# A change to a kernel

A Trainium2 kernel in Tile. Each change is traced through the code before it is run; then its result is given, and at the end why.

## The inputs

From the reference program:

~~~python
kernel_name = 'mk_adj_ffn_d2_adj_256_29ed36'
~~~

The reference program's inputs, by name, type and shape:

~~~text
x: float32 [2708, 256]
adj: int32 [2708, 2708]
L0_gnn_Wq: float32 [256, 256]
L0_gnn_bq: float32 [256]
L0_gnn_Wk: float32 [256, 256]
L0_gnn_bk: float32 [256]
L0_gnn_Wv: float32 [256, 256]
L0_gnn_bv: float32 [256]
L0_ffn_Wr: float32 [256, 8]
L0_ffn_br: float32 [8]
L0_ffn_ln_g: float32 [8, 256]
L0_ffn_ln_b: float32 [8, 256]
L0_ffn_W1: float32 [8, 256, 1024]
L0_ffn_b1: float32 [8, 1024]
L0_ffn_W2: float32 [8, 1024, 256]
L0_ffn_b2: float32 [8, 256]
L1_gnn_W_fc: float32 [256, 256]
L1_gnn_b_fc: float32 [256]
L1_gnn_w_att: float32 [512]
L1_gnn_b_att: float32 []
L1_ffn_gate_w: float32 [256, 8]
L1_ffn_gate_b: float32 [8]
L1_ffn_W1: float32 [8, 256, 512]
L1_ffn_b1: float32 [8, 512]
L1_ffn_W2: float32 [8, 512, 256]
L1_ffn_b2: float32 [8, 256]
~~~

## The kernel

This version passes the check below. Parts that the changes do not touch are left out, as marked.

~~~python
from contextlib import ExitStack
from functools import partial
import concourse.bass as bass
import concourse.tile as tile
from concourse import mybir
from concourse.masks import make_identity
from concourse._compat import with_exitstack
F32 = mybir.dt.float32
I32 = mybir.dt.int32
FP8 = mybir.dt.float8e4
U32 = mybir.dt.uint32
BF16 = mybir.dt.bfloat16
AF = mybir.ActivationFunctionType
ALU = mybir.AluOpType
AX = mybir.AxisListType
PSUM = bass.MemoryType.PSUM
P = 128
N = 2708
D = 256
DC = D // P
E = 8
BN = 512
EPS = 1e-5
NT = (N + P - 1) // P
ROWS = [min(P, N - t * P) for t in range(NT)]
BLOCKS = [
# ... lines 27 to 29 left out
GROUP = 4
BIG = 32768.0
LAG = 2
LAG1 = 3
GROUPS = [6, 6, 4, 3, 3]
FULL_AFTER = {16: 24}
SURE = -(-2 * N // P)
CAP = (NT + 1) * P
SLOTS = (2 * N - E) // P + E
RING = 4
OFTEN = (46, 48)
AHEAD = 3
DROW = D + 2
FAR = 1 << 20
IDLE = E * CAP
@with_exitstack
def adj_ffn_kernel(ctx: ExitStack, tc: tile.TileContext, a: dict, out: bass.AP):
    nc = tc.nc
    const = ctx.enter_context(tc.tile_pool(name="const", bufs=1))
    small = ctx.enter_context(tc.tile_pool(name="small", bufs=4))
    rows = ctx.enter_context(tc.tile_pool(name="rows", bufs=3))
    routing = ctx.enter_context(tc.tile_pool(name="routing", bufs=4))
    dram = ctx.enter_context(tc.tile_pool(name="dram", bufs=1, space=bass.MemoryType.DRAM))
    misc = ctx.enter_context(tc.tile_pool(name="misc", bufs=2, space=PSUM))
    ctx.enter_context(tc.manual_schedule(engines={mybir.EngineType.SP}))
    ident = const.tile([P, P], F32, name="ident")
    make_identity(nc, ident)
    minus_half = const.tile([P, 2], F32, name="minus_half")
    nc.gpsimd.memset(minus_half, -0.5)
    minus_big = const.tile([P, P], BF16, name="minus_big")
    nc.vector.tensor_scalar(minus_big, ident, -BIG, None, ALU.mult)
    ones = const.tile([P, P], BF16, name="ones")
    nc.gpsimd.memset(ones, 1.0)
    before = const.tile([P, P], BF16, name="before")
    nc.gpsimd.affine_select(
        before, ones, pattern=[[1, P]], base=0, channel_multiplier=-1,
        compare_op=ALU.is_gt, fill=0.0,
    )
    once_twice = const.tile([P, 2, 2], F32, name="once_twice")
    for i, value in enumerate((1.0, 1.0 + EPS, EPS, EPS * EPS)):
        nc.gpsimd.memset(once_twice[:, i // 2, i % 2 : i % 2 + 1], value)
    ints = const.tile([P, 1 + E], I32, name="ints")
    part = const.tile([P, 1], F32, name="part")
    nc.gpsimd.iota(ints[:, :1], pattern=[[0, 1]], base=0, channel_multiplier=1)
    nc.vector.tensor_copy(part, ints[:, :1])
    unit = const.tile([P, E], F32, name="unit")
    nc.gpsimd.memset(unit, 1.0)
    expert_ids = const.tile([P, E], F32, name="expert_ids")
    nc.gpsimd.iota(ints[:, 1 : 1 + E], pattern=[[1, E]], base=0, channel_multiplier=0)
    nc.vector.tensor_copy(expert_ids, ints[:, 1 : 1 + E])
    whole_i = const.tile([P, NT + 1], I32, name="whole_i")
    whole = const.tile([P, NT + 1], F32, name="whole")
    nc.gpsimd.iota(whole_i, pattern=[[P, NT + 1]], base=0, channel_multiplier=0)
    nc.vector.tensor_copy(whole, whole_i)
    regions = const.tile([P, E], F32, name="regions")
    nc.vector.tensor_scalar(regions, expert_ids, float(CAP), None, ALU.mult)
    token = const.tile([P, NT], I32, name="token")
    nc.gpsimd.iota(token, pattern=[[P, NT]], base=0, channel_multiplier=1)
    nobody = const.tile([P, DROW], F32, name="nobody")
    nc.vector.memset(nobody, 0.0)
    nobody_i = const.tile([P, 1], I32, name="nobody_i")
    nc.gpsimd.iota(nobody_i, pattern=[[0, 1]], base=N, channel_multiplier=1)
    nc.vector.tensor_copy(nobody.bitcast(I32)[:, D : D + 1], nobody_i)
    def load_bcast(name, n, c0=0):
        t = const.tile([P, n], F32, name=f"{name}_b")
        nc.gpsimd.dma_start(t, a[name][c0 : c0 + n].partition_broadcast(P))
        return t
    bq = const.tile([P, DC], F32, name="bq")
    nc.gpsimd.dma_start(bq, a["L0_gnn_bq"])
    bv_b = load_bcast("L0_gnn_bv", D)
    br_b = load_bcast("L0_ffn_br", E)
    gb_b = load_bcast("L1_ffn_gate_b", E)
    bfc_b = load_bcast("L1_gnn_b_fc", D)
    wdst_b = load_bcast("L1_gnn_w_att", D, D)
    def load_dmajor(pool, name, n, eng=None):
        t = pool.tile([P, DC, n], F32, name=f"{name}_w")
        (eng or nc.sync).dma_start(t, a[name].rearrange("(c p) n -> p c n", p=P))
        return t
    wr = load_dmajor(const, "L0_ffn_Wr", E, nc.gpsimd)
    wg = load_dmajor(const, "L1_ffn_gate_w", E, nc.gpsimd)
    wfc = const.tile([P, DC, D + 1], F32, name="wfc")
    nc.gpsimd.dma_start(wfc[:, :, :D], a["L1_gnn_W_fc"].rearrange("(c p) n -> p c n", p=P))
    for c in range(DC):
        junk = small.tile([P, D], F32, name="junk", bufs=1)
        nc.vector.scalar_tensor_tensor(
            junk, wfc[:, c, :D], 1.0, wdst_b,
            op0=ALU.mult, op1=ALU.mult, accum_out=wfc[:, c, D : D + 1],
        )
    def norm_stats(src, r):
        st = small.tile([P, 6], F32, name="ln_st")
        mv = small.tile([P, 2], F32, name="ln_mv")
        rs = small.tile([P, 2, 2], F32, name="ln_rs")
        nc.vector.bn_stats(st[:r], src)
        nc.vector.bn_aggr(mv[:r], st[:r])
        nc.vector.scalar_tensor_tensor(
            rs[:r, 0], once_twice[:r, 0], mv[:r, 1:2], once_twice[:r, 1],
            op0=ALU.mult, op1=ALU.add,
        )
        nc.gpsimd.tensor_tensor(rs[:r, 1], rs[:r, 0], minus_half[:r], ALU.pow)
        return mv[:r, 0:1], rs[:r, 1, 0:1], rs[:r, 1, 1:2]
    def normed(dst, src, mean, factor):
        nc.vector.tensor_scalar(dst, src, mean, factor, op0=ALU.subtract, op1=ALU.mult)
    def to_columns(dst, src, r):
        tp = misc.tile([P, GROUP, P], F32, name="misc")
        for c in range(DC):
            nc.tensor.transpose(tp[:, c, :r], src[:, c * P : (c + 1) * P], ident[:r, :r])
        nc.scalar.copy(dst, tp[:, :DC, :r])
    def all_sum(pool, sums, w, name):
        spread = pool.tile([P, DC, P], F32, name="spread")
        nc.vector.tensor_copy(spread, sums.unsqueeze(2).to_broadcast([P, DC, P]))
        ps = misc.tile([P, GROUP, P], F32, name="misc").rearrange("p g n -> p (g n)")
        for c in range(DC):
            nc.tensor.matmul(
                ps[:, :D], spread[:, c, :], w[:, c, :D], start=(c == 0), stop=(c == DC - 1)
            )
        total = const.tile([P, D], F32, name=name)
        nc.vector.tensor_copy(total, ps[:, :D])
        return total
    def over_sum(raw, r, total):
        z = small.tile([P, 3], F32, name="z")
        nc.vector.tensor_scalar(z[:r, 0:1], raw[:r, D : D + 1], 0.0, None, ALU.is_equal)
        nc.vector.scalar_tensor_tensor(
            z[:r, 1:2], z[:r, 0:1], float(N), raw[:r, D : D + 1], op0=ALU.mult, op1=ALU.add
        )
        nc.vector.reciprocal(z[:r, 2:3], z[:r, 1:2])
        nc.vector.scalar_tensor_tensor(
            raw[:r, :D], total[:r], z[:r, 0:1], raw[:r, :D], op0=ALU.mult, op1=ALU.add
        )
        return z[:r, 2:3]
    class Line:
        def __init__(self, gap):
            self.gap, self.waiting, self.running, self.since = gap, [], [], gap
        def add(self, steps):
            self.waiting.append(steps)
        def step(self):
            self.since += 1
            if self.waiting and self.since >= self.gap:
                self.running.append(self.waiting.pop(0))
                self.since = 0
            self.running = [s for s in self.running if next(s, self) is not self]
        def busy(self):
            return bool(self.waiting or self.running)
        def finish(self):
            while self.busy():
                self.step()
    def layer0_attention(line):
        with ExitStack() as scope, ExitStack() as until_last:
            last = len(BLOCKS) - 1
            pool = scope.enter_context(tc.tile_pool(name="att0", bufs=1))
            wide = until_last.enter_context(tc.tile_pool(name="wide0", bufs=2, side="right"))
            ps_acc = scope.enter_context(tc.tile_pool(name="acc0", bufs=4, space=PSUM))
            ps_s = scope.enter_context(tc.tile_pool(name="s0", bufs=2, space=PSUM))
            xnT = pool.tile([P, DC, N], F32, name="xnT")
            v = pool.tile([P, NT, D + 1], F32, name="v")
            nc.gpsimd.memset(v[:, :, D : D + 1], 1.0)
            aT = wide.tile([P, DC, D], F32, name="aT", bufs=1)
            cq = wide.tile([P, DC], F32, name="cq", bufs=1)
            def of_block(b, name, shape, dtype, bufs=None):
                if b < last:
                    return wide.tile(shape, dtype, name=name, bufs=bufs)
                return pool.tile(shape, dtype, name=f"{name}_last", bufs=bufs)
            xin = {}
            def load_x(t):
                xin[t] = rows.tile([P, D], F32, name="xin", bufs=9)
                nc.sync.dma_start(xin[t][: ROWS[t]], a["x"][t * P : t * P + ROWS[t], :])
            def load_mask(b, i, into):
                q = N // 4
                for j, t in enumerate(BLOCKS[b][2]):
                    r = ROWS[t]
                    adj = wide.tile([P, q], I32, name="adj", bufs=4)
                    nc.sync.dma_start(
                        adj[:r], a["adj"][t * P : t * P + r, i * q : (i + 1) * q]
                    )
                    nc.vector.tensor_scalar(
                        into[:r, j, i * q : (i + 1) * q], adj[:r], 0, None, ALU.is_le,
                        saturate=False,
                    )
                    yield
            def mask_of(b):
                n = len(BLOCKS[b][2])
                apart = of_block(b, "apart", [P, n, N], FP8)
                for j, t in enumerate(BLOCKS[b][2]):
                    if ROWS[t] < P:
                        nc.gpsimd.memset(apart[:, j, :], 0.0)
                return apart
            def norm(t):
                r, src = ROWS[t], xin.pop(t)
                mean, factor, _ = norm_stats(src[:r], r)
                xn = rows.tile([P, D], F32, name="xn", bufs=4)
                normed(xn[:r], src[:r], mean, factor)
                return xn
            def prepare(t, xn):
                r = ROWS[t]
                to_columns(xnT[:, :, t * P : t * P + r], xn[:r], r)
                ps = misc.tile([P, GROUP, P], F32, name="misc").rearrange("p g n -> p (g n)")
                for c in range(DC):
                    nc.tensor.matmul(
                        ps[:r, :D], xnT[:, c, t * P : t * P + r], wv[:, c, :],
                        start=(c == 0), stop=(c == DC - 1),
                    )
                nc.scalar.copy(v[:r, t, :D], ps[:r, :D])
            with tc.tile_pool(name="fold", bufs=1, side="right") as fold:
                wq = load_dmajor(fold, "L0_gnn_Wq", D)
                wk = load_dmajor(fold, "L0_gnn_Wk", D)
                load_x(0)
                load_x(1)
                wv = load_dmajor(wide, "L0_gnn_Wv", D)
                for t in range(2, 6):
                    load_x(t)
                first = [norm(t) for t in range(4)]
                flat = []
                for w in (wq, wk):
                    f = fold.tile([P, DC, D], F32, name=f"flat{len(flat)}")
                    for o in range(DC):
                        tp = misc.tile([P, GROUP, P], F32, name="misc")
                        for c in range(DC):
                            nc.tensor.transpose(tp[:, c, :], w[:, c, o * P : (o + 1) * P], ident)
                        nc.scalar.copy(f[:, o, :].rearrange("p (c n) -> p c n", c=DC), tp[:, :DC, :])
                    flat.append(f)
                for j in range(DC):
                    ps = ps_s.tile([P, BN], F32, name="s")
# ... lines 251 to 256 left out
                for d in range(DC):
                    ps = ps_s.tile([P, BN], F32, name="s")
# ... lines 259 to 264 left out
            def queries(b):
                b0, nb, _ = BLOCKS[b]
                g = of_block(b, "g", [P, DC, nb], F32)
                for d in range(DC):
                    ps = misc.tile([P, GROUP, P], F32, name="misc").rearrange("p g n -> p (g n)")
                    for c in range(DC):
                        nc.tensor.matmul(
                            ps[:, :nb], aT[:, c, d * P : (d + 1) * P], xnT[:, c, b0 : b0 + nb],
                            start=(c == 0), stop=(c == DC - 1),
                        )
                    nc.scalar.activation(
                        g[:, d, :nb], ps[:, :nb], AF.Identity, bias=cq[:, d : d + 1]
                    )
                return g
            def scores(b, k, g, apart, mT):
                b0, nb, ts_ = BLOCKS[b]
                kr, k0 = ROWS[k], k * P
                ps = ps_s.tile([P, BN], F32, name="s")
# ... lines 283 to 300 left out
            def attend(b, k, p, accs):
                kr = ROWS[k]
                for j, t in enumerate(BLOCKS[b][2]):
                    r = ROWS[t]
                    nc.tensor.matmul(
                        accs[j][:r], p[:kr, j * P : j * P + r], v[:kr, k, :],
                        start=(k == 0), stop=(k == NT - 1),
                    )
            def finish(t, raw, total):
                r, xr = ROWS[t], xin.pop(t)
                rinv = over_sum(raw, r, total)
                nc.vector.scalar_tensor_tensor(
                    raw[:r, :D], raw[:r, :D], rinv, bv_b[:r], op0=ALU.mult, op1=ALU.add
                )
                neg = rows.tile([P, D], F32, name="neg", bufs=2)
                nc.vector.tensor_scalar(neg[:r], raw[:r, :D], 0.0, None, ALU.min)
                nc.scalar.activation(neg[:r], neg[:r], AF.Exp)
                yield
                nc.vector.scalar_tensor_tensor(
                    neg[:r], neg[:r], -1.0, raw[:r, :D], op0=ALU.add, op1=ALU.max
                )
                x1 = rows.tile([P, D], F32, name="x1")
                nc.vector.tensor_add(x1[:r], neg[:r], xr[:r])
                yield from experts0.route(t, x1)
            def evict(b, accs, total):
                for j, t in enumerate(BLOCKS[b][2]):
                    raw = rows.tile([P, D + 1], F32, name="raw", bufs=6)
                    (nc.scalar.copy if j % 2 else nc.vector.tensor_copy)(
                        raw[: ROWS[t]], accs[j][: ROWS[t]]
                    )
                    line.add(finish(t, raw, total))
            apart = mask_of(0)
            for t in range(4):
                prepare(t, first[t])
            for _ in load_mask(0, 0, apart):
                pass
            g = queries(0)
            late, total, accs = [], None, None
            for b, (b0, nb, ts_) in enumerate(BLOCKS):
                mT = of_block(b, "mT", [P, NT, nb], FP8)
                nc.gpsimd.memset(mT[:, NT - 1, :], 0.0)
                later_mask = iter(())
                if b + 1 < len(BLOCKS):
                    apart_next = mask_of(b + 1)
                    later_mask = (x for i in range(4) for x in load_mask(b + 1, i, apart_next))
                for k in range(NT):
                    if b == 0:
                        if k + 6 < NT:
                            load_x(k + 6)
                        if k % 5 == 0 and k < 15:
                            for _ in load_mask(0, k // 5 + 1, apart):
                                pass
                        if k + 4 < NT:
                            prepare(k + 4, norm(k + 4))
                    j = k - (2 if b == last else NT - 1 - GROUP)
                    if 0 <= j < len(ts_):
                        load_x(ts_[j])
                    late.append((b, k, scores(b, k, g, apart, mT)))
                    if len(late) > LAG:
                        b_, k_, p = late.pop(0)
                        if k_ == 0:
                            accs = [
                                ps_acc.tile([P, D + 1], F32, name="acc") for _ in BLOCKS[b_][2]
# ... lines 364 to 367 left out
                    if b == 0 and k == NT - 1:
                        sums = wide.tile([P, DC], F32, name="sums", bufs=1)
# ... lines 370 to 391 left out
    def layer1_attention(mTs, line):
        with ExitStack() as scope:
            pool = scope.enter_context(tc.tile_pool(name="att1", bufs=2))
            ps_acc = scope.enter_context(tc.tile_pool(name="acc1", bufs=6, space=PSUM))
            parts = pool.tile([P, NT, 3, D + 1], BF16, name="parts", bufs=1)
            nc.gpsimd.memset(parts[:, NT - 1], 0.0)
            sums_of = pool.tile([P, DC, NT], F32, name="sums_of", bufs=1)
            x2s = {}
            def load_x2(t):
                x2s[t] = rows.tile([P, D], F32, name="xin", bufs=9)
                nc.sync.dma_start(x2s[t][: ROWS[t]], xd0[t * P : t * P + ROWS[t], :])
            def normed_rows(t):
                r = ROWS[t]
                load_x2(t)
                x2 = x2s.pop(t)
                mean, factor, _ = norm_stats(x2[:r], r)
                xn = rows.tile([P, D], F32, name="xn", bufs=4)
                normed(xn[:r], x2[:r], mean, factor)
                return xn
            def columns(t, xn):
                r = ROWS[t]
                xT = pool.tile([P, DC, P], F32, name="xT")
                to_columns(xT[:, :, :r], xn[:r], r)
                nc.vector.tensor_reduce(sums_of[:, :, t], xT[:, :, :r], AX.X, ALU.add)
                return xT
            def values(t, xT):
                r = ROWS[t]
                ps = misc.tile([P, GROUP, P], F32, name="misc").rearrange("p g n -> p (g n)")
# ... lines 420 to 424 left out
                e = pool.tile([P, D + 1], F32, name="e", bufs=3)
# ... lines 426 to 428 left out
                rest = pool.tile([P, D + 1], F32, name="rest", bufs=3)
# ... lines 430 to 435 left out
            def attend(ts_, k, accs):
                for t, acc in zip(ts_, accs):
                    r, mT, q0 = ROWS[t], mTs[t // GROUP], t % GROUP * P
                    for i in range(3):
                        nc.tensor.matmul(
                            acc[:r], mT[:, k, q0 : q0 + r], parts[:, k, i],
                            start=(k == 0 and i == 0), stop=(k == NT - 1 and i == 2),
                        )
            def finish(t, raw, total):
                r, x2 = ROWS[t], x2s.pop(t)
                rinv = over_sum(raw, r, total)
                yield
                nc.vector.tensor_add(x2[:r], x2[:r], bfc_b[:r])
                x3 = rows.tile([P, D], F32, name="x1")
                nc.vector.scalar_tensor_tensor(
                    x3[:r], raw[:r, :D], rinv, x2[:r], op0=ALU.mult, op1=ALU.add
                )
                yield from experts1.route(t, x3)
            def evict(ts_, accs, total):
                for j, (t, acc) in enumerate(zip(ts_, accs)):
                    raw = rows.tile([P, D + 1], F32, name="raw", bufs=6)
                    (nc.scalar.copy if j % 2 else nc.vector.tensor_copy)(
                        raw[: ROWS[t]], acc[: ROWS[t]]
                    )
                    line.add(finish(t, raw, total))
# ... lines 461 to 463 left out
            for g, wide in enumerate(GROUPS):
                ts_ = list(range(g0, g0 + wide))
                accs = [ps_acc.tile([P, D + 1], F32, name="acc") for _ in ts_]
                line.gap = NT // wide
                for k in range(NT + (LAG1 if g == 0 else 0)):
                    if g == 0:
                        if k + 2 < NT:
                            ahead.append(normed_rows(k + 2))
                        if k < NT:
                            now = cols
# ... lines 474 to 476 left out
                        if k >= LAG1:
                            attend(ts_, k - LAG1, accs)
                    else:
                        attend(ts_, k, accs)
                        line.step()
                    j = k - (NT - 1 - wide if wide > GROUP else NT // 2)
                    if 0 <= j < wide:
                        load_x2(ts_[j])
                    if g > 0:
                        if not experts1.begun and experts1.routed >= experts1.early:
                            experts1.begin()
                if g == 0:
                    sums = pool.tile([P, DC], F32, name="sums", bufs=1)
                    nc.vector.tensor_reduce(sums, sums_of, AX.X, ALU.add)
                    total = all_sum(pool, sums, wfc, "total1")
                evict(ts_, accs, total)
                g0 += wide
    def pack_weights(name, hidden, own_norm):
        hc = hidden // P
        w2 = DC * hidden
        b2 = w2 + hc * D
        b1 = b2 + D
        ln = b1 + hc
        row = ln + (2 * DC if own_norm else 0)
        packed = dram.tile([E * P, row], F32, name=f"{name}_packed")
        def pack(e):
            to = packed[e * P : (e + 1) * P, :]
            nc.sync.dma_start(
                to[:, :w2].rearrange("p (c h) -> p c h", c=DC),
                a[f"{name}_W1"][e].rearrange("(c p) h -> p c h", p=P),
            )
            nc.sync.dma_start(
                to[:, w2:b2].rearrange("p (f d) -> p f d", f=hc),
                a[f"{name}_W2"][e].rearrange("(f p) d -> p f d", p=P),
            )
            nc.sync.dma_start(to[:, b2:b1], a[f"{name}_b2"][e].partition_broadcast(P))
            nc.sync.dma_start(to[:, b1:ln], a[f"{name}_b1"][:, e, :])
            if own_norm:
                with nc.allow_non_contiguous_dma(reason="a few small vectors"):
                    nc.sync.dma_start(to[:, ln : ln + DC], a[f"{name}_ln_g"][:, :, e])
                    nc.sync.dma_start(to[:, ln + DC : row], a[f"{name}_ln_b"][:, :, e])
        background.extend(partial(pack, e) for e in range(E))
        return packed, hc, w2, b2, b1, ln, row
    class Experts:
        def __init__(self, layer, hidden, packed_weights, w_gate, gate_bias, own_norm, xd, disp, early):
            self.hidden, self.packed_weights, self.own_norm = hidden, packed_weights, own_norm
            self.w_gate, self.gate_bias, self.xd, self.disp = w_gate, gate_bias, xd, disp
            self.seen = const.tile([P, E], BF16, name=f"seen{layer}")
            nc.vector.memset(self.seen, 0.0)
            self.routed, self.begun = 0, False
            self.written = []
            self.groups = [f"written{layer}", f"late{layer}", f"apart{layer}", f"after{layer}"]
            self.early = early
            n = FULL_AFTER[early]
            runs = [(0, 0, n // RING), (n, 0, -(-(SURE - n) // RING))]
            self.number = const.tile([P, SLOTS, 2], F32, name=f"number{layer}")
            number_i = const.tile([P, SLOTS], I32, name=f"number_i{layer}")
            for s0, c0, size in runs:
                nc.gpsimd.iota(
                    number_i[:, s0 : s0 + size * RING], pattern=[[1, size], [size, RING]], base=c0,
                    channel_multiplier=0,
                )
            s0 = n + runs[1][2] * RING
            nc.gpsimd.iota(
                number_i[:, s0:], pattern=[[1, SLOTS - s0]], base=s0 - n, channel_multiplier=0
            )
            nc.vector.tensor_copy(self.number[:, :, 0], number_i)
            nc.vector.tensor_scalar(
                self.number[:, :, 1], self.number[:, :, 0], float(P), None, ALU.mult
            )
        def other_rows(self, start, late=True):
            groups = [self.groups[0]] if late else []
            if self.begun:
                groups.append(self.groups[1])
            for group in groups:
                tc.declare_no_dep(start.ins, group=group, reason="other rows of disp")
                tc.add_to_no_dep_group(group, start.ins)
            if late:
                self.written.append(start.ins)
        def beside_early(self, start):
            if self.begun:
                tc.declare_no_dep(start.ins, group=self.groups[2], reason="other rows of xd")
                tc.add_to_no_dep_group(self.groups[3], start.ins)
        def behind_written(self, start):
            for ins in self.written:
                tc.add_manual_dep(
                    start.ins, ins.name,
                    mybir.DependencyInfo(
                        mybir.DependencyClass.Sync, mybir.DependencyReason.DATA
                    ),
                    reason="rows of disp",
                )
            self.written = []
        def route(self, t, x):
            own_norm, xd, disp, seen = self.own_norm, self.xd, self.disp, self.seen
            w_gate, gate_bias = self.w_gate, self.gate_bias
            r = ROWS[t]
            rows2 = [routing.tile([P, DROW], F32, name=f"row{j}") for j in range(2)]
            mean, once, twice = norm_stats(x[:r], r)
            yield
            self.beside_early(nc.sync.dma_start(xd[t * P : t * P + r, :], x[:r]))
            if own_norm:
                xt = rows.tile([P, D], F32, name="xn", bufs=4)[:r]
                normed(xt, x[:r], mean, once)
                normed(rows2[0][:r, :D], x[:r], mean, twice)
            else:
                xt = rows2[0][:r, :D]
                normed(xt, x[:r], mean, once)
            nc.gpsimd.tensor_copy(
                rows2[0].bitcast(I32)[:r, D : D + 1], token[:r, t : t + 1]
            )
            nc.vector.tensor_copy(rows2[1][:r, : D + 1], rows2[0][:r, : D + 1])
            yield
            gT = routing.tile([P, DC, P], F32, name="gT", bufs=2)
            to_columns(gT[:, :, :r], xt, r)
            yield
            ps = misc.tile([P, GROUP, P], F32, name="misc").rearrange("p g n -> p (g n)")
# ... lines 594 to 598 left out
            lg = small.tile([P, E], F32, name="lg")
            nc.vector.tensor_add(lg[:r], ps[:r, :E], gate_bias[:r])
            best = small.tile([P, E], F32, name="best")
            which = small.tile([P, E], U32, name="which")
# ... lines 603 to 605 left out
            p = small.tile([P, E], F32, name="p")
            den = small.tile([P, 2], F32, name="den")
            nc.vector.tensor_scalar(p[:r], best[:r], best[:r, 0:1], None, ALU.subtract)
            nc.scalar.activation(p[:r, :k], p[:r, :k], AF.Exp, accum_out=den[:r, 0:1])
            hot = small.tile([P, 2, E], F32, name="hot")
# ... lines 611 to 614 left out
            sel = small.tile([P, E], BF16, name="sel")
# ... lines 616 to 620 left out
            ps = misc.tile([P, GROUP, P], F32, name="misc").rearrange("p g n -> p (g n)")
# ... lines 622 to 628 left out
            at = small.tile([P, E], F32, name="at")
# ... lines 630 to 634 left out
            to = small.tile([P, 2], I32, name="to")
            with nc.allow_low_precision("whole numbers below 2**24"):
                nc.vector.tensor_reduce(to[:r], hot[:r], AX.X, ALU.add)
            for j in range(2):
                self.other_rows(
                    nc.gpsimd.indirect_dma_start(
                        disp[:], bass.IndirectOffsetOnAxis(ap=to[:r, j : j + 1], axis=0),
                        rows2[j][:r], None,
                    )
                )
            self.routed += 1
        def place(self, s0, s1):
            one, number, disp = self.one, self.number, self.disp
            all_chunks = s0 > 0
            ps = misc.tile([P, GROUP, P], F32, name="misc").rearrange("p g n -> p (g n)")
            nc.tensor.matmul(ps[:, :E], ones, self.seen, start=True, stop=True)
            n_e = one.tile([P, E], F32, name=f"n_e{s0}")
            nc.vector.tensor_copy(n_e, ps[:, :E])
            if all_chunks:
                end = one.tile([P, E], I32, name="end")
                nc.vector.tensor_add(end, n_e, regions)
                for e in range(E):
                    at = nc.values_load(
                        end[0:1, e : e + 1], min_val=e * CAP, max_val=e * CAP + N,
                        engines=(mybir.EngineType.SP,),
                        skip_runtime_bounds_check_because="an expert has at most N tokens",
                    )
                    self.other_rows(nc.sync.dma_start(disp[bass.ds(at, P), :], nobody))
            tab = one.tile([P, NT, E], F32, name="tab")
            nc.vector.tensor_tensor(
                tab, n_e.unsqueeze(1).to_broadcast([P, NT, E]),
                whole[:, 1 - all_chunks : NT + 1 - all_chunks].unsqueeze(2).to_broadcast([P, NT, E]),
                ALU.is_gt if all_chunks else ALU.is_ge,
            )
            chunks = one.tile([P, E], F32, name=f"chunks{s0}")
            nc.vector.tensor_reduce(chunks, tab.rearrange("p t e -> p e t"), AX.X, ALU.add)
            if all_chunks:
                nc.vector.tensor_sub(chunks, chunks, self.taken)
            last = one.tile([P, E], F32, name=f"last{s0}")
            first = one.tile([P, E], F32, name=f"first{s0}")
            nc.vector.tensor_tensor_scan(last, unit, chunks, 0.0, op0=ALU.mult, op1=ALU.add)
            nc.vector.tensor_sub(first, last, chunks)
            offset = one.tile([P, E], F32, name=f"offset{s0}")
            change = one.tile([P, E - 1], F32, name=f"change{s0}")
# ... lines 679 to 685 left out
            passed = one.tile([P, n, E], F32, name=f"passed{s0}")
            nc.vector.tensor_tensor(
                passed, number[:, s0:s1, 0].unsqueeze(2).to_broadcast([P, n, E]),
                last.unsqueeze(1).to_broadcast([P, n, E]), ALU.is_ge,
            )
            nc.vector.tensor_reduce(self.expert[:, s0:s1], passed, AX.X, ALU.add)
            row = one.tile([P, n], F32, name=f"row{s0}")
            if all_chunks:
                some = one.tile([P, n], F32, name="some")
                nc.vector.tensor_scalar(
                    some, passed[:, :, E - 1], -1.0, 1.0, op0=ALU.mult, op1=ALU.add
                )
            nc.vector.tensor_mul(
                passed[:, :, : E - 1], passed[:, :, : E - 1],
                change.unsqueeze(1).to_broadcast([P, n, E - 1]),
            )
            nc.vector.tensor_reduce(row, passed[:, :, : E - 1], AX.X, ALU.add)
            nc.vector.scalar_tensor_tensor(
                row, row, offset[:, 0:1], number[:, s0:s1, 1], op0=ALU.add, op1=ALU.add
            )
            if all_chunks:
                self.used = one.tile([P, 1], I32, name="used")
                nc.vector.tensor_scalar(self.used, last[:, E - 1 : E], float(s0), None, ALU.add)
                nc.vector.scalar_tensor_tensor(
                    row, row, -float(IDLE), some, op0=ALU.add, op1=ALU.mult
                )
                nc.vector.tensor_scalar(
                    self.token_row[:, s0:s1], row, float(IDLE), None, ALU.add
                )
            else:
                nc.vector.tensor_copy(self.token_row[:, s0:s1], row)
                self.taken = one.tile([P, E], F32, name="taken")
                nc.vector.tensor_scalar(last, last, float(n), None, ALU.min)
                nc.vector.tensor_scalar(first, first, float(n), None, ALU.min)
                nc.vector.tensor_sub(self.taken, last, first)
            same = one.tile([P, SLOTS], F32, name=f"same{s0}")
            r0 = max(s0, RING)
            if s0 < RING:
                nc.vector.memset(same[:, :RING], 0.0)
            nc.vector.tensor_tensor(
                same[:, r0:s1], self.expert[:, r0:s1], self.expert[:, r0 - RING : s1 - RING],
                ALU.is_equal,
            )
            weights = one.tile([P, n], F32, name=f"weights{s0}")
            nc.vector.tensor_scalar(
                weights, self.expert[:, s0:s1], float(P), part[:, 0:1], op0=ALU.mult, op1=ALU.add
            )
            nc.vector.scalar_tensor_tensor(
                self.weight_row[:, s0:s1], same[:, s0:s1], float(FAR), weights,
                op0=ALU.mult, op1=ALU.add,
            )
        def begin(self):
            assert self.routed >= self.early
            self.begun = True
            self.scope = ExitStack()
            self.one = self.scope.enter_context(
                tc.tile_pool(name=f"ffn{self.hidden}", bufs=1, side="right")
            )
            self.expert = self.one.tile([P, SLOTS], F32, name="expert")
            self.token_row = self.one.tile([P, SLOTS], I32, name="token_row")
            self.weight_row = self.one.tile([P, SLOTS], I32, name="weight_row")
            self.place(0, FULL_AFTER[self.early])
            row = self.packed_weights[-1]
            self.ring = [self.one.tile([P, row], F32, name=f"ring{i}") for i in range(RING)]
            rows_ = [self.fetch_rows(s) for s in range(AHEAD)]
            self.fetched = [(self.fetch_weights(s), rows_[s]) for s in range(AHEAD)]
        def fetch_weights(self, s):
            w, packed = self.ring[s % RING], self.packed_weights[0]
            nc.gpsimd.indirect_dma_start(
                w, None, packed[:],
                bass.IndirectOffsetOnAxis(ap=self.weight_row[:, s : s + 1], axis=0),
                bounds_check=E * P - 1, oob_is_err=False,
            )
            return w
        def fetch_rows(self, s):
            disp = self.disp
            xg = self.one.tile([P, DROW], F32, name="xg", bufs=RING + 2)
# ... lines 763 to 773 left out
        def run(self, line):
            with (
                self.scope,
                tc.tile_pool(name="ffn2", bufs=2, side="right") as two,
                tc.tile_pool(name="ps_mm", bufs=2, space=PSUM) as ps_mm,
                tc.tile_pool(name="ps_tp", bufs=2, space=PSUM) as ps_tp,
                tc.tile_pool(name="ps_acc", bufs=2, space=PSUM) as ps_acc,
            ):
                self.slots(two, ps_mm, ps_tp, ps_acc, line)
        def slots(self, two, ps_mm, ps_tp, ps_acc, line):
            hidden, own_norm, xd = self.hidden, self.own_norm, self.xd
            _, hc, w2, b2, b1, ln, row = self.packed_weights
            def up(w, xg):
                tp = ps_tp.tile([P, GROUP, P], F32, name="tp")
                for c in range(DC):
                    nc.tensor.transpose(tp[:, c, :], xg[:, c * P : (c + 1) * P], ident)
                xe = two.tile([P, DC, P], F32, name="xe")
# ... lines 791 to 799 left out
                bias2 = two.tile([P, D], F32, name="bias2")
                nc.vector.tensor_copy(bias2, w[:, b2:b1])
                hT = two.tile([P, hc, P], F32, name="hT")
                for g in range(0, hc, GROUP):
                    ps = ps_mm.tile([P, GROUP, P], F32, name="mm")
# ... lines 805 to 819 left out
            def down(s, w, xg, hT, bias2, then):
                ps = ps_acc.tile([P, D], F32, name="acc")
# ... lines 822 to 826 left out
                then()
                y = two.tile([P, D], F32, name="y", bufs=3)
                nc.vector.tensor_add(y, ps, bias2)
                nc.vector.tensor_scalar(y, y, xg[:, D + 1 : D + 2], None, ALU.mult)
                start = nc.gpsimd.indirect_dma_start(
                    xd[:],
                    bass.IndirectOffsetOnAxis(ap=xg.bitcast(I32)[:, D : D + 1], axis=0),
                    y, None, compute_op=ALU.add,
                )
                if s < FULL_AFTER[self.early]:
                    tc.declare_no_dep(start.ins, group=self.groups[3], reason="other rows of xd")
                    tc.add_to_no_dep_group(self.groups[2], start.ins)
            n = FULL_AFTER[self.early]
            line.gap = 1
            placed, behind = False, None
            def slot(s):
                nonlocal placed, behind
                w, xg = self.fetched[s]
                hT, bias2 = up(w, xg)
                line.step()
                def fetch():
                    if s + AHEAD < SLOTS and s + AHEAD == len(self.fetched):
                        self.fetched.append((self.fetch_weights(s + AHEAD), self.fetch_rows(s + AHEAD)))
# ... lines 850 to 859 left out
                if s % 5 == 4 and background:
                    background.pop(0)()
            def in_a_row(s0, s1):
                nonlocal behind
                for s in range(s0, s1):
                    slot(s)
                down(*behind, lambda: None)
                behind = None
            in_a_row(0, OFTEN[0])
            used = nc.values_load(
                self.used[0:1, 0:1], min_val=SURE, max_val=SLOTS,
                skip_runtime_bounds_check_because="a sum of rounded-up parts",
            )
            with tc.If(used > OFTEN[0]):
                in_a_row(OFTEN[0], OFTEN[1])
                with tc.If(used > OFTEN[1]):
                    in_a_row(OFTEN[1], SLOTS)
    background = []
    xd0 = dram.tile([N + P, D], F32, name="xd0")
    xd1 = dram.tile([N + P, D], F32, name="xd1")
    disps = [dram.tile([E * CAP + P, DROW], F32, name=f"disp{i}") for i in range(2)]
    for disp in disps:
        background.append(partial(nc.sync.dma_start, disp[IDLE:, :], nobody))
    packed0 = pack_weights("L0_ffn", 1024, True)
    packed1 = pack_weights("L1_ffn", 512, False)
    experts0 = Experts(0, 1024, packed0, wr, br_b, True, xd0, disps[0], 16)
    experts1 = Experts(1, 512, packed1, wg, gb_b, False, xd1, disps[1], 16)
    for xd in (xd0, xd1):
        background.append(partial(nc.sync.dma_start, xd[N:, :], nobody[:, :D]))
    neighbours = [
        dram.tile([P, NT, nb], FP8, name=f"neighbours{b}") for b, (_, nb, _) in enumerate(BLOCKS)
# ... lines 891 to 893 left out
    with tc.tile_pool(name="mask", bufs=1) as mp:
        mTs = [
            mp.tile([P, NT, nb], FP8, name=f"mT{b}") for b, (_, nb, _) in enumerate(BLOCKS)
        ]
        background.extend(
            partial(nc.sync.dma_start, mTs[b], neighbours[b][:]) for b in range(len(BLOCKS))
        )
# ... lines 901 to 918 left out
def kernel(**inputs):
# ... lines 920 to 923 left out
    for name, v in _laid_out(inputs).items():
        arrays[f"in_{name}_dram"] = v
        aps[name] = nc.dram_tensor(
            f"in_{name}_dram", v.shape, mybir.dt.from_np(v.dtype), kind="ExternalInput"
        ).ap()
    out = nc.dram_tensor("out_0_dram", (N, D), F32, kind="ExternalOutput").ap()
# ... lines 930 to 934 left out
~~~

## The check

Each version is built for the chip and then run in the instruction-level simulator with its race detector on. The run must end, and the outputs must be finite and agree with the reference within bounds. A version can fail by a data race, a semaphore race, a deadlock, NaN or inf, wrong values, a read of memory that it has not written, or a refusal by the build. The simulator fills memory that was never written with NaN and refuses most reads of bytes that still belong to an earlier tile. Tile gives a tile its slot at its first write; tiles of one tag take their slots in the order in which the code first writes them, while other ready work may be reordered; a deadlock over slots is found when the kernel is built. The race detector takes semaphore waits and drains, with what follows from them, as order. Queue order serves between TensorE's matmuls and transposes, except in the row-tile case below; on another engine it does not order a compute instruction's write after an earlier compute instruction's read, whatever the distance. It also counts as data races, when nothing orders them, two engines on one PSUM bank and 32-partition quadrant, reads included; two matmuls from different row tiles of one tiling mode into one bank and quadrant; and two Pool instructions in which different Q7 cores both read or both write the same 16 partitions, the cores being counted from each operand's start partition. A wait on an engine's compute instruction covers its earlier compute instructions. Most reads of SBUF or PSUM bytes last written under another tensor's name are refused, padding included.

## Change 1, to the kernel above

~~~diff
--- before.py
+++ after.py
@@ -31,7 +31,7 @@
 BIG = 32768.0
 LAG = 2
 LAG1 = 3
-GROUPS = [6, 6, 4, 3, 3]
+GROUPS = [6, 6, 5, 3, 2]
 FULL_AFTER = {16: 24}
 SURE = -(-2 * N // P)
 CAP = (NT + 1) * P
@@ -69,9 +69,11 @@
     for i, value in enumerate((1.0, 1.0 + EPS, EPS, EPS * EPS)):
         nc.gpsimd.memset(once_twice[:, i // 2, i % 2 : i % 2 + 1], value)
     ints = const.tile([P, 1 + E], I32, name="ints")
-    part = const.tile([P, 1], F32, name="part")
+    part = const.tile([P, 3], F32, name="part")
     nc.gpsimd.iota(ints[:, :1], pattern=[[0, 1]], base=0, channel_multiplier=1)
-    nc.vector.tensor_copy(part, ints[:, :1])
+    nc.vector.tensor_copy(part[:, 0:1], ints[:, :1])
+    nc.vector.tensor_scalar(part[:, 1:2], part[:, 0:1], -1.0, -float(N), op0=ALU.mult, op1=ALU.add)
+    nc.vector.tensor_scalar(part[:, 2:3], part[:, 0:1], float(N), None, ALU.add)
     unit = const.tile([P, E], F32, name="unit")
     nc.gpsimd.memset(unit, 1.0)
     expert_ids = const.tile([P, E], F32, name="expert_ids")
@@ -90,9 +92,12 @@
     nobody_i = const.tile([P, 1], I32, name="nobody_i")
     nc.gpsimd.iota(nobody_i, pattern=[[0, 1]], base=N, channel_multiplier=1)
     nc.vector.tensor_copy(nobody.bitcast(I32)[:, D : D + 1], nobody_i)
+    constants = []
     def load_bcast(name, n, c0=0):
         t = const.tile([P, n], F32, name=f"{name}_b")
-        nc.gpsimd.dma_start(t, a[name][c0 : c0 + n].partition_broadcast(P))
+        constants.append(
+            partial(nc.gpsimd.dma_start, t, a[name][c0 : c0 + n].partition_broadcast(P))
+        )
         return t
     bq = const.tile([P, DC], F32, name="bq")
     nc.gpsimd.dma_start(bq, a["L0_gnn_bq"])
@@ -101,20 +106,24 @@
     gb_b = load_bcast("L1_ffn_gate_b", E)
     bfc_b = load_bcast("L1_gnn_b_fc", D)
     wdst_b = load_bcast("L1_gnn_w_att", D, D)
-    def load_dmajor(pool, name, n, eng=None):
+    def load_dmajor(pool, name, n):
         t = pool.tile([P, DC, n], F32, name=f"{name}_w")
-        (eng or nc.sync).dma_start(t, a[name].rearrange("(c p) n -> p c n", p=P))
+        nc.sync.dma_start(t, a[name].rearrange("(c p) n -> p c n", p=P))
         return t
-    wr = load_dmajor(const, "L0_ffn_Wr", E, nc.gpsimd)
-    wg = load_dmajor(const, "L1_ffn_gate_w", E, nc.gpsimd)
+    wr = const.tile([P, DC, E], F32, name="wr")
+    wg = const.tile([P, DC, E], F32, name="wg")
     wfc = const.tile([P, DC, D + 1], F32, name="wfc")
-    nc.gpsimd.dma_start(wfc[:, :, :D], a["L1_gnn_W_fc"].rearrange("(c p) n -> p c n", p=P))
-    for c in range(DC):
-        junk = small.tile([P, D], F32, name="junk", bufs=1)
-        nc.vector.scalar_tensor_tensor(
-            junk, wfc[:, c, :D], 1.0, wdst_b,
-            op0=ALU.mult, op1=ALU.mult, accum_out=wfc[:, c, D : D + 1],
+    for to, name in ((wr, "L0_ffn_Wr"), (wg, "L1_ffn_gate_w"), (wfc[:, :, :D], "L1_gnn_W_fc")):
+        constants.append(
+            partial(nc.gpsimd.dma_start, to, a[name].rearrange("(c p) n -> p c n", p=P))
         )
+    def dst_column():
+        for c in range(DC):
+            junk = small.tile([P, D], F32, name="junk", bufs=1)
+            nc.vector.scalar_tensor_tensor(
+                junk, wfc[:, c, :D], 1.0, wdst_b,
+                op0=ALU.mult, op1=ALU.mult, accum_out=wfc[:, c, D : D + 1],
+            )
     def norm_stats(src, r):
         st = small.tile([P, 6], F32, name="ln_st")
         mv = small.tile([P, 2], F32, name="ln_mv")
@@ -236,7 +245,16 @@
                 wv = load_dmajor(wide, "L0_gnn_Wv", D)
                 for t in range(2, 6):
                     load_x(t)
-                first = [norm(t) for t in range(4)]
+                with tc.manual_schedule(
+                    engines={mybir.EngineType.DVE, mybir.EngineType.Pool}
+                ):
+                    first = [norm(t) for t in range(4)]
+                    for start in constants:
+                        start()
+                    apart = mask_of(0)
+                    for _ in load_mask(0, 0, apart):
+                        pass
+                dst_column()
                 flat = []
                 for w in (wq, wk):
                     f = fold.tile([P, DC, D], F32, name=f"flat{len(flat)}")
@@ -329,11 +347,8 @@
                         raw[: ROWS[t]], accs[j][: ROWS[t]]
                     )
                     line.add(finish(t, raw, total))
-            apart = mask_of(0)
             for t in range(4):
                 prepare(t, first[t])
-            for _ in load_mask(0, 0, apart):
-                pass
             g = queries(0)
             late, total, accs = [], None, None
             for b, (b0, nb, ts_) in enumerate(BLOCKS):
@@ -352,6 +367,8 @@
                                 pass
                         if k + 4 < NT:
                             prepare(k + 4, norm(k + 4))
+                    if b == 0 and k >= NT - GROUP:
+                        experts0.fill(k - (NT - GROUP))
                     j = k - (2 if b == last else NT - 1 - GROUP)
                     if 0 <= j < len(ts_):
                         load_x(ts_[j])
@@ -479,7 +496,7 @@
                     else:
                         attend(ts_, k, accs)
                         line.step()
-                    j = k - (NT - 1 - wide if wide > GROUP else NT // 2)
+                    j = k - (NT - 1 - wide if wide > GROUP + 1 else NT // 2)
                     if 0 <= j < wide:
                         load_x2(ts_[j])
                     if g > 0:
@@ -528,15 +545,16 @@
             self.groups = [f"written{layer}", f"late{layer}", f"apart{layer}", f"after{layer}"]
             self.early = early
             n = FULL_AFTER[early]
-            runs = [(0, 0, n // RING), (n, 0, -(-(SURE - n) // RING))]
+            size = -(-(SURE - n) // RING)
+            runs = [(0, 0, n // RING, 1), (n, size - 1, size, -1)]
             self.number = const.tile([P, SLOTS, 2], F32, name=f"number{layer}")
             number_i = const.tile([P, SLOTS], I32, name=f"number_i{layer}")
-            for s0, c0, size in runs:
+            for s0, c0, size, step in runs:
                 nc.gpsimd.iota(
-                    number_i[:, s0 : s0 + size * RING], pattern=[[1, size], [size, RING]], base=c0,
-                    channel_multiplier=0,
-                )
-            s0 = n + runs[1][2] * RING
+                    number_i[:, s0 : s0 + size * RING], pattern=[[step, size], [size, RING]],
+                    base=c0, channel_multiplier=0,
+                )
+            s0 = n + size * RING
             nc.gpsimd.iota(
                 number_i[:, s0:], pattern=[[1, SLOTS - s0]], base=s0 - n, channel_multiplier=0
             )
@@ -544,6 +562,12 @@
             nc.vector.tensor_scalar(
                 self.number[:, :, 1], self.number[:, :, 0], float(P), None, ALU.mult
             )
+        def fill(self, i):
+            regions_ = self.disp[:IDLE, :].rearrange("(e t p) d -> p e t d", e=E, p=P)
+            start = nc.sync.dma_start(
+                regions_[:, :, i], nobody.unsqueeze(1).to_broadcast([P, E, DROW])
+            )
+            tc.declare_no_dep(start.ins, group=self.groups[0], reason="other rows of disp")
         def other_rows(self, start, late=True):
             groups = [self.groups[0]] if late else []
             if self.begun:
@@ -571,6 +595,8 @@
             own_norm, xd, disp, seen = self.own_norm, self.xd, self.disp, self.seen
             w_gate, gate_bias = self.w_gate, self.gate_bias
             r = ROWS[t]
+            if own_norm and t + GROUP <= NT:
+                self.fill(t + GROUP)
             rows2 = [routing.tile([P, DROW], F32, name=f"row{j}") for j in range(2)]
             mean, once, twice = norm_stats(x[:r], r)
             yield
@@ -650,16 +676,6 @@
             nc.tensor.matmul(ps[:, :E], ones, self.seen, start=True, stop=True)
             n_e = one.tile([P, E], F32, name=f"n_e{s0}")
             nc.vector.tensor_copy(n_e, ps[:, :E])
-            if all_chunks:
-                end = one.tile([P, E], I32, name="end")
-                nc.vector.tensor_add(end, n_e, regions)
-                for e in range(E):
-                    at = nc.values_load(
-                        end[0:1, e : e + 1], min_val=e * CAP, max_val=e * CAP + N,
-                        engines=(mybir.EngineType.SP,),
-                        skip_runtime_bounds_check_because="an expert has at most N tokens",
-                    )
-                    self.other_rows(nc.sync.dma_start(disp[bass.ds(at, P), :], nobody))
             tab = one.tile([P, NT, E], F32, name="tab")
             nc.vector.tensor_tensor(
                 tab, n_e.unsqueeze(1).to_broadcast([P, NT, E]),
@@ -695,6 +711,20 @@
                 nc.vector.tensor_scalar(
                     some, passed[:, :, E - 1], -1.0, 1.0, op0=ALU.mult, op1=ALU.add
                 )
+            marked = all_chunks and not self.own_norm
+            if marked:
+                end = one.tile([P, E], F32, name="end")
+                change_end = one.tile([P, E - 1], F32, name="change_end")
+                passed_end = one.tile([P, n, E], F32, name="passed_end")
+                nc.vector.tensor_add(end, n_e, regions)
+                nc.vector.tensor_sub(change_end, end[:, 1:], end[:, : E - 1])
+                nc.vector.tensor_mul(
+                    passed_end[:, :, : E - 1], passed[:, :, : E - 1],
+                    change_end.unsqueeze(1).to_broadcast([P, n, E - 1]),
+                )
+                nc.vector.tensor_copy(
+                    passed_end[:, :, E - 1 :], end[:, 0:1].unsqueeze(1).to_broadcast([P, n, 1])
+                )
             nc.vector.tensor_mul(
                 passed[:, :, : E - 1], passed[:, :, : E - 1],
                 change.unsqueeze(1).to_broadcast([P, n, E - 1]),
@@ -706,6 +736,8 @@
             if all_chunks:
                 self.used = one.tile([P, 1], I32, name="used")
                 nc.vector.tensor_scalar(self.used, last[:, E - 1 : E], float(s0), None, ALU.add)
+                if marked:
+                    self.mark_rows(s0, passed_end, row)
                 nc.vector.scalar_tensor_tensor(
                     row, row, -float(IDLE), some, op0=ALU.add, op1=ALU.mult
                 )
@@ -733,6 +765,19 @@
             nc.vector.scalar_tensor_tensor(
                 self.weight_row[:, s0:s1], same[:, s0:s1], float(FAR), weights,
                 op0=ALU.mult, op1=ALU.add,
+            )
+        def mark_rows(self, s0, ends, row):
+            n = SLOTS - s0
+            left = self.one.tile([P, n], F32, name="left")
+            self.has = self.one.tile([P, n], I32, name="has")
+            self.instead = self.one.tile([P, n, 2], I32, name="instead")
+            nc.vector.tensor_reduce(left, ends, AX.X, ALU.add)
+            nc.vector.tensor_sub(left, left, row)
+            nc.vector.tensor_scalar(left, left, part[:, 0:1], None, ALU.is_gt)
+            nc.vector.tensor_scalar(self.has, left, -1.0, None, ALU.mult)
+            nc.vector.memset(self.instead, 0)
+            nc.vector.tensor_scalar(
+                self.instead[:, :, 0], left, part[:, 1:2], part[:, 2:3], op0=ALU.mult, op1=ALU.add
             )
         def begin(self):
             assert self.routed >= self.early
@@ -827,10 +872,19 @@
                 then()
                 y = two.tile([P, D], F32, name="y", bufs=3)
                 nc.vector.tensor_add(y, ps, bias2)
-                nc.vector.tensor_scalar(y, y, xg[:, D + 1 : D + 2], None, ALU.mult)
+                to = xg.bitcast(I32)[:, D : D + 2]
+                if not own_norm and s >= FULL_AFTER[self.early]:
+                    i = s - FULL_AFTER[self.early]
+                    to = two.tile([P, 2], I32, name="to", bufs=3)
+                    nc.vector.tensor_tensor(
+                        to, xg.bitcast(I32)[:, D : D + 2],
+                        self.has[:, i : i + 1].to_broadcast([P, 2]), ALU.bitwise_and,
+                    )
+                    nc.vector.tensor_tensor(to, to, self.instead[:, i], ALU.bitwise_or)
+                nc.vector.tensor_scalar(y, y, to.bitcast(F32)[:, 1:2], None, ALU.mult)
                 start = nc.gpsimd.indirect_dma_start(
                     xd[:],
-                    bass.IndirectOffsetOnAxis(ap=xg.bitcast(I32)[:, D : D + 1], axis=0),
+                    bass.IndirectOffsetOnAxis(ap=to[:, 0:1], axis=0),
                     y, None, compute_op=ALU.add,
                 )
                 if s < FULL_AFTER[self.early]:
@@ -877,13 +931,12 @@
     background = []
     xd0 = dram.tile([N + P, D], F32, name="xd0")
     xd1 = dram.tile([N + P, D], F32, name="xd1")
-    disps = [dram.tile([E * CAP + P, DROW], F32, name=f"disp{i}") for i in range(2)]
-    for disp in disps:
-        background.append(partial(nc.sync.dma_start, disp[IDLE:, :], nobody))
+    disp = dram.tile([E * CAP + P, DROW], F32, name="disp")
+    background.append(partial(nc.sync.dma_start, disp[IDLE:, :], nobody))
     packed0 = pack_weights("L0_ffn", 1024, True)
     packed1 = pack_weights("L1_ffn", 512, False)
-    experts0 = Experts(0, 1024, packed0, wr, br_b, True, xd0, disps[0], 16)
-    experts1 = Experts(1, 512, packed1, wg, gb_b, False, xd1, disps[1], 16)
+    experts0 = Experts(0, 1024, packed0, wr, br_b, True, xd0, disp, 16)
+    experts1 = Experts(1, 512, packed1, wg, gb_b, False, xd1, disp, 16)
     for xd in (xd0, xd1):
         background.append(partial(nc.sync.dma_start, xd[N:, :], nobody[:, :D]))
     neighbours = [
~~~

### Trace

1. Hunks in diff order.
- `GROUPS` becomes [6, 6, 5, 3, 2].
- `part` grows to [P, 3].
- Constant loads go into a list, started later.
- `wr` and `wg` become plain const tiles, and the `wfc` column moves into `dst_column`.
- Four norms, the constants and the first mask run under a DVE/Pool manual schedule.
- `experts0.fill` is called in block 0 and from `route`.
- The load threshold becomes `wide > GROUP + 1`.
- The late `number` run counts down.
- The `nobody` writes at expert ends go away.
- `passed_end`, `mark_rows`, `has`, `instead` and the masked `to` in `down` are new.
- Both layers share one `disp`.

2. Groups: 6+6+5+3+2 = 22 = NT, since ceil(2708/128) = 22. Five accumulators fit `acc1` bufs=6, one bank each beside two misc banks.
Could `raw` (6) or `xin` (9) run out?
- Group 1 has gap 3 and starts six finishes at k=0..15, so `since` is large afterwards.
- Group 2 has gap 22//5 = 4. It starts at 0, 4, 8, 12, 16, 20, and the last `raw` is consumed at k=21. Evict then takes 5 of 6.
- Group 3 has gap 7. `since` reaches 7 at k=5, so starts come at 5, 12, 19, and two wait. Evict takes 3, for 5 live.
- Group 4 has gap 11. Starts come at 8 and 19, three wait, and evict adds 2, for 5 live. The slots it takes belong to finished tiles.
- `xin`: group 2 loads at k=11..15. The 10th and 11th tiles of groups 1 and 2 need the first two freed, which happened by k=5.
No cycle arises there.

3. Does `experts1` still begin? The 16th finish starts at group 4, k=8. It needs a handful of one-per-k steps, so `routed >= 16` comes before k=21. What follows the loop is partly hidden.

4. Deferred constants: who writes before the first read? `bq` is still loaded at once. `bv_b`, `br_b`, `gb_b`, `bfc_b`, `wdst_b`, `wr`, `wg` and `wfc` are written by `for start in constants: start()`. `dst_column()` is traced after that, and finish, route and `all_sum` come later still. `wfc[:, :, :D]` and column D are separate writes, as before. Loads through Pool of F32 to F32 are plain DMAs.

5. Manual block: SP order is wq, wk, x0, x1, wv, x2..x5, then four `adj` tiles with bufs=4. `xin` holds 6 of 9, and `xn` holds 4 of 4 with no fifth requested before `prepare` reads the first. DVE waits on Pool `pow` and on SP loads, both traced earlier. No wait points forward. `apart` now lives beside `fold`, but `wide` already lay open beneath `fold` with `wv` in it. The pool's total cannot be formed from the printed lines.

6. Filling: `(e t p) d -> p e t d` with IDLE = 8·2944 gives t = 0..22. `regions_[:, :, i]` is [128, 8, 258], and the source is `nobody` with a stride-0 expert axis, which a DMA source may have. Partition p gets token N+p at chunk row p. Fills 0..3 come at k=18..21 of block 0. `route(t)` fills t+4 while t+4 <= 22, so t=18 fills 22. All 23 chunks of every region are written.

7. Can an unordered fill strike a scatter? Fill t+4 declares no dependence on `written0`. Scatters traced before it come from routes begun no later than t, and a tile t' can place at most at row 128(t'+1)-1 of a region. Fill t+4 begins at row 128(t+4), so the rows are disjoint. A later scatter needs the fill done. The fill is never added to `written0` by `add_to_no_dep_group`, so the scatter keeps its dependence. The printed xd code uses two mirrored groups with a declaration on each side, which fits a one-sided declaration. Fills 21 and 22 may follow `begin()`; then they wait on early fetches, which were traced earlier.

8. Do late reads wait for fills? `behind_written` makes them wait on scatters. Routes 19..21 scatter after fill 22 and depend on it, so the order follows transitively, beside the ordinary tracked dependence. How `fetch_rows` declares itself is left out.

9. Shared `disp`: layer 1 scatters exempt only `written1` and `late1`. Layer 0 reads stay as WAR dependences. Both kinds of scatter issue from Pool, so a wait before the first scatter also precedes the others.

10. Stale rows in layer 1: do early slots read them? 16 tiles give 4096 rows = 32 chunks, and eight remainders lose at most 7, leaving 25 ≥ 24 full chunks. Early slots are therefore fresh. Late slots are masked by `s >= FULL_AFTER`.

11. Mask arithmetic: the sum of `passed_end` telescopes to end[expert]. `row` at the call is the chunk start, because `mark_rows` precedes the `-IDLE` rewrite. With 40 rows left, `left > p` holds for p=0..39. `has` = -1 there, else 0. `instead` = left·(-(p+N)) + (p+N), that is 0 or N+p, exact below 2^24. For an unused slot the row lies at or past expert 7's end, so `left` ≤ 0 and the row is masked. Stale data is finite (layer 0 rows or `nobody`), so y times 0.0 is 0 into unique rows N+p.

12. Operands: the AND and OR run on all-I32 SBUF operands, and the Trainium skill's page on DVE scalar operands and raw-bit mode says these are exact on raw 32 bits. The two pointer scalars of `part` are both F32, as that page requires. `to.bitcast(F32)[:, 1:2]` is the kept weight bits. Column D is still the token.

13. `number`: size = ceil(19/4) = 5, and slot 24+4i+r gets 4-i+5r, a permutation of 0..19: slot 24 gives 4, slot 27 gives 19, slot 40 gives 0. The tail starts at 44 with 20. SLOTS = 42+8 = 50, so it ends at 25. `used > 46` still matches because slots from 44 hold s-24.
Suspicion: number 19 may be unused at slot 27. Then expert = 8 and the weight rows exceed `E * P - 1`, so the ring keeps finite old weights. Slot 31 differs in expert and fetches afresh. Its token rows are IDLE, whose rows are `nobody`. The `same` chain holds.

14. `down` indexes `has` with i = 0..25 and n = 26. Fetching slot 24 requires the late placement, so `has` exists before. Space: `passed_end` 832 B, `left` and `has` 104 B each, `instead` 208 B and small rows, in layer 1, whose ring rows (2308 words) are far shorter than layer 0's.

15. Weighing: no certain fault was found. The riskiest new access is the fill unordered with earlier scatters. It is closed by `self.fill(t + GROUP)` lying above every row that tiles up to t can use, and by the fill staying out of `written0`. Residual doubt lies in the hidden fetch lines and in the nested manual schedule. The forecast is that the version passes.

Verdict before the run: it passes the check (chance of passing: 77 in 100).

### Result

The version passed the check. It also gave the right result on a Trainium2 chip.

## Why change 1 passed

A near version produced NaN or inf:

~~~text
NonfiniteError: disp0_128 has 19092 nan elements, 57.8125%
~~~

From that version to this one (the hunks that bear on the fault; 3 others are left out):

~~~diff
--- before.py
+++ after.py
@@ -368,4 +368,6 @@
                         if k + 4 < NT:
                             prepare(k + 4, norm(k + 4))
+                    if b == 0 and k >= NT - GROUP:
+                        experts0.fill(k - (NT - GROUP))
                     j = k - (2 if b == last else NT - 1 - GROUP)
                     if 0 <= j < len(ts_):
@@ -561,4 +563,10 @@
                 self.number[:, :, 1], self.number[:, :, 0], float(P), None, ALU.mult
             )
+        def fill(self, i):
+            regions_ = self.disp[:IDLE, :].rearrange("(e t p) d -> p e t d", e=E, p=P)
+            start = nc.sync.dma_start(
+                regions_[:, :, i], nobody.unsqueeze(1).to_broadcast([P, E, DROW])
+            )
+            tc.declare_no_dep(start.ins, group=self.groups[0], reason="other rows of disp")
         def other_rows(self, start, late=True):
             groups = [self.groups[0]] if late else []
@@ -588,4 +596,6 @@
             w_gate, gate_bias = self.w_gate, self.gate_bias
             r = ROWS[t]
+            if own_norm and t + GROUP <= NT:
+                self.fill(t + GROUP)
             rows2 = [routing.tile([P, DROW], F32, name=f"row{j}") for j in range(2)]
             mean, once, twice = norm_stats(x[:r], r)
@@ -920,11 +932,10 @@
     xd0 = dram.tile([N + P, D], F32, name="xd0")
     xd1 = dram.tile([N + P, D], F32, name="xd1")
-    disps = [dram.tile([E * CAP + P, DROW], F32, name=f"disp{i}") for i in range(2)]
-    for disp in disps:
-        background.append(partial(nc.sync.dma_start, disp[IDLE:, :], nobody))
+    disp = dram.tile([E * CAP + P, DROW], F32, name="disp")
+    background.append(partial(nc.sync.dma_start, disp[IDLE:, :], nobody))
     packed0 = pack_weights("L0_ffn", 1024, True)
     packed1 = pack_weights("L1_ffn", 512, False)
-    experts0 = Experts(0, 1024, packed0, wr, br_b, True, xd0, disps[0], 16)
-    experts1 = Experts(1, 512, packed1, wg, gb_b, False, xd1, disps[1], 16)
+    experts0 = Experts(0, 1024, packed0, wr, br_b, True, xd0, disp, 16)
+    experts1 = Experts(1, 512, packed1, wg, gb_b, False, xd1, disp, 16)
     for xd in (xd0, xd1):
         background.append(partial(nc.sync.dma_start, xd[N:, :], nobody[:, :D]))
~~~

The most fragile point is the tail of an expert's last chunk in `disp`. The change deletes the per-expert writes `disp[bass.ds(at, P), :], nobody`, yet late slots still gather whole 128-row chunks.

In the near version nothing replaces those writes, and only `disp[IDLE:, :]` gets `nobody`. Its message counts 19092 NaN elements. 19092 / 258 is 74 rows, and 74/128 is 57.8125%, so likely 54 routed rows and 74 never-written ones were gathered from `disp0`. A mask on `to`, such as `down` applies here in layer 1, acts only after `up` has taken the gathered rows, so it could not help.

In the passing version `fill` writes `nobody` to all 23 chunks of every region: 0 to 3 at k=18..21, then t+4 from `route`. Layer 0 tails are therefore nobody-rows with token N+p and weight 0. Layer 1 uses the same `disp`, so its tails hold finite layer 0 or `nobody` rows, and `has` and `instead` turn their token and weight into N+p and 0.

The deciding rule is the checker's, confirmed by the message: the simulator fills memory that was never written with NaN, and the never-written rows of `disp0` in DRAM are read as NaN. The exemption of the fills from `written0` is safe by the code: scatters already traced from tiles up to t stay below row 128(t+1) of a region, and the fill starts at 128(t+4).

The trace in hindsight. The forecast was right. Step 6 decides it, with steps 7, 10 and 11: fills cover chunks 0..22, earlier scatters lie below them, the early layer 1 slots are full (25 against 24), and the late ones are masked. Steps 3, 5 and 8 rested partly on left-out lines: the middle of `route`, what follows the group loop, `BLOCKS` and `fetch_rows`. Step 7's claim that a later scatter keeps its dependence on a fill was inferred from the mirrored xd groups. The pass is consistent with that and settles, for the simulator, the doubt over the hidden fetch lines and the nested manual schedule.

To carry over. When writes that pad the end of a gathered region are removed, check that every row a full-width gather can reach is written beforehand with finite data. A mask applied after the gathered rows are used does not cover unwritten rows.
